# A change to a kernel

A Trainium2 kernel in Tile for eight cores. Each change is traced through the code before it is run; then its result is given, and at the end why.

## The inputs

From the reference program:

~~~python
kernel_name = 'mk_conv_preact_d2_conv_nchw192_r2_d7508c'
~~~

The reference program's inputs, by name, type and shape, before any split over the cores:

~~~text
x: bfloat16 [8, 96, 48, 48]
L0_conv_in_proj_w: bfloat16 [384, 96]
L0_conv_conv_w: bfloat16 [192, 1, 3, 3]
L0_conv_conv_b: bfloat16 [192]
L0_conv_x_proj_w: bfloat16 [4, 44, 192]
L0_conv_dt_w: bfloat16 [4, 192, 12]
L0_conv_dt_b: bfloat16 [4, 192]
L0_conv_A_logs: bfloat16 [768, 16]
L0_conv_Ds: bfloat16 [768]
L0_conv_ln_w: bfloat16 [192]
L0_conv_ln_b: bfloat16 [192]
L0_conv_out_proj_w: bfloat16 [96, 192]
L1_conv_w_qkv: bfloat16 [288, 96]
L1_conv_w_dw: bfloat16 [288, 1, 3, 3]
L1_conv_w_proj: bfloat16 [96, 96]
~~~

## The kernel

This version passes the check below. Parts that the changes do not touch are left out, as marked.

~~~python
import numpy as np
import ml_dtypes
import concourse.bass as bass
from concourse import mybir
from concourse.kernels.custom_comms import mesh
BF = mybir.dt.bfloat16
F32 = mybir.dt.float32
ALU = mybir.AluOpType
AF = mybir.ActivationFunctionType
AX = mybir.AxisListType
NB = 8
C = 96
DI = 192
H = 48
W = 48
L = H * W
TS = L // 8
OWN = DI // 8
HD = 12
SCALE = HD ** -0.5
GROUPS = [list(range(8))]
ALL8 = ("core_a", "core_b", "hbm")
KBASE = {0: 0, 2: 24, 1: 64, 3: 88}
POOL_HC = (3, 6, 9)
DEBT = 3.0
AT0 = 12.6
QK_LIMIT = 12.0
AT1 = 23.0
def input_shard_spec():
    return {
        "L0_conv_dt_w": (None, ALL8, None),
        "L0_conv_dt_b": (None, ALL8),
    }
def _tables():
    bf = ml_dtypes.bfloat16
    mask = np.zeros((8, 96, 2), np.float32)
    mask[1:, :, 0] = 1.0
    mask[:7, :, 1] = 1.0
    sel = np.zeros((128, 3, 32), np.float32)
    for p in range(128):
        for g in range(3):
            sel[p, g, 8 * g + p // 16] = 1.0
    gavg = np.zeros((96, 96), np.float32)
    for a in range(96):
        for b in range(96):
            if a // 3 == b // 3:
                gavg[a, b] = 1.0 / 3.0
    nb = np.zeros((128, 128), np.float32)
    for p in range(128):
        for q in range(128):
            if p // 32 == q // 32 and p % 32 < 24 and q % 32 < 24 and (p % 32) // 12 == (q % 32) // 12:
                nb[p, q] = 1.0
    cen = np.zeros((96, 2, 2, 96), np.float32)
    for a in range(2):
        for o in range(2):
            cen[:, a, o, :] = -1.0 / DI
            if a == o:
                cen[:, a, o, :] += np.eye(96)
    seln = np.zeros((8, 96), np.float32)
    for h in range(8):
        seln[h, 12 * h:12 * h + 12] = 1.0
    return dict(mask=mask, sel=sel.astype(bf), gavg=gavg,
                nb=nb.astype(bf), cen=cen, seln=seln.astype(bf),
                ident=np.eye(128, dtype=np.float32).astype(bf))
def kernel(tc, ins, outs):
    nc = tc.nc
    out = outs[0]
    x = ins["x"]
    pid = nc.partition_id()
    tab = {k: nc.inline_tensor(v, name="tab_" + k) for k, v in _tables().items()}
    with (
        tc.sbuf_pool(name="wts", bufs=1) as wp,
        tc.sbuf_pool(name="big", bufs=1) as bp,
        tc.tile_pool(name="dram", bufs=2, space=bass.MemoryType.DRAM) as dp,
        tc.psum_pool(name="ps", bufs=1) as pp,
    ):
        def work():
            return pp.tile([128, 512], F32, name="wk", tag="wk", bufs=2)
        TMP = {"xpd": "Br", "inw": "Cr", "cen": "dr", "xpB": "ur", "opw": "h", "wpr": "h"}
        NBUF = {"Br": 2, "Cr": 2, "dr": 2, "ur": 2, "h": 3}
        def setup_tile(name, shape, dt):
            if name in TMP:
                return bp.tile(shape, dt, name=name, tag=TMP[name], bufs=NBUF[TMP[name]])
            return wp.tile(shape, dt, name=name)
        def load(name, shape, src, dt=BF, eng=None):
            t = setup_tile(name, shape, dt)
            (eng or nc.sync).dma_start(out=t[:], in_=src)
            return t
        xo = bp.tile([96, L], BF, name="xo", tag="xxall", bufs=2)
# ... lines 90 to 103 left out
        dtb16 = wp.tile([128, 1], BF, name="dtb16")
# ... lines 105 to 107 left out
        al16 = wp.tile([128, 4, 3], BF, name="al16")
# ... lines 109 to 111 left out
        ds16 = wp.tile([96, 2, 4], BF, name="ds16")
# ... lines 113 to 119 left out
        wq = wp.tile([64, 96], BF, name="wq")
        dwq = wp.tile([64, 9], BF, name="dwq")
# ... lines 122 to 126 left out
        wpr = load("wpr", [96, 96], ins["L1_conv_w_proj"][:, :], eng=nc.gpsimd)
        nb = load("nb", [128, 128], tab["nb"][:, :])
        cen = load("cen", [96, 2, 2, 96], tab["cen"][:, :, :, :], F32)
        cenb = wp.tile([96, 2, 2, 96], BF, name="cenb")
        nc.vector.tensor_copy(cenb[:], cen[:])
        seln = load("seln", [8, 96], tab["seln"][:, :])
        def const(name, val, p=128):
            t = wp.tile([p, 1], F32, name=name)
            nc.vector.memset(t[:], val)
            return t
# ... lines 137 to 139 left out
        ones96 = wp.tile([96, 96], BF, name="ones96")
        nc.vector.memset(ones96[:], 1.0)
        def gn_coeffs(mv, ab, tagp):
            e2 = bp.tile([96, 2], F32, name="gne", tag="gne", bufs=2)
            nc.vector.tensor_mul(e2[:, 1:2], mv[:, 0:1], mv[:, 0:1])
            nc.vector.tensor_add(e2[:, 1:2], e2[:, 1:2], mv[:, 1:2])
            nc.vector.tensor_copy(e2[:, 0:1], mv[:, 0:1])
            ps = work()
            nc.tensor.matmul(ps[0:96, 0:2], gavg[:], e2[:], start=True, stop=True)
            g = bp.tile([96, 4], F32, name="gng", tag="gng", bufs=2)
# ... lines 150 to 156 left out
        st = bp.tile([96, 5, 6], F32, name="st1")
        for i in range(5):
            nc.vector.bn_stats(st[:, i, :], xo[:, 512 * i:min(512 * i + 512, L)])
        mv1 = bp.tile([96, 2], F32, name="mv1")
        nc.vector.bn_aggr(mv1[:], st[:])
        ab1 = bp.tile([96, 2], F32, name="ab1")
        gn_coeffs(mv1, ab1, "x")
        abg = wp.tile([96, 8, 2], F32, name="abg")
        mesh.tile_mesh_allgather_device(tc, abg[:], ab1[:], "R P F -> S P R F", replica_groups=GROUPS, stream="y")
        abm = wp.tile([96, 2, 8, 2], F32, name="abm")
        for e in range(2):
            nc.vector.tensor_scalar_mul(abm[:, e, :, :], abg[:], mask[:, 0, e:e + 1])
        W1T = wp.tile([96, 9, 2, 96], BF, name="W1T")
        t9 = bp.tile([96, 2, 9, 96], BF, name="t9", tag="xxall", bufs=2)
# ... lines 171 to 174 left out
        def transposes(dst2d, srcs, copy_eng):
            n = len(srcs)
            for i0 in range(0, n, 8):
                m = min(8, n - i0)
                ps = pp.tile([128, 8, 128], BF, name="tp", tag="wk", bufs=2)
                wmax = 0
                for j in range(m):
                    s = srcs[i0 + j]
                    r, cc = s.shape[0], s.shape[1]
                    wmax = r
                    nc.tensor.transpose(ps[0:cc, j, 0:r], s, ident[0:r, 0:r])
                copy_eng(dst2d[:, i0 * wmax:(i0 + m) * wmax].rearrange("p (m r) -> p m r", m=m), ps[0:96, 0:m, 0:wmax])
        def acopy(o, i):
            nc.scalar.activation(o, i, AF.Copy)
        def vcopy(o, i):
            nc.vector.tensor_copy(o, i)
        transposes(W1T[:].rearrange("p t a o -> p (t a o)"), [t9[:, a, t, :] for t in range(9) for a in range(2)], acopy)
        WzT = wp.tile([96, 2, 96], BF, name="WzT")
        transposes(WzT[:].rearrange("p a o -> p (a o)"), [inw[:, 2 + a, :] for a in range(2)], vcopy)
        cb = wp.tile([96, 2], F32, name="cb")
        nc.vector.tensor_copy(cb[:], cb16[:])
        WBC = wp.tile([96, 2, 128], BF, name="WBC")
        transposes(WBC[:].rearrange("p a o -> p (a o)"), [xpB[:, 96 * a:96 * a + 96] for a in range(2)], vcopy)
        Wdt = wp.tile([96, 2, 2, 64], BF, name="Wdt")
        nc.vector.memset(Wdt[:], 0.0)
        psd = work()
        for a in range(2):
            for o in range(2):
# ... lines 203 to 207 left out
        dtb = wp.tile([128, 1], F32, name="dtb")
        nc.vector.tensor_copy(dtb[:], dtb16[:])
        Acol = wp.tile([128, 4, 3], F32, name="Acol")
        nc.scalar.activation(Acol[:], al16[:], AF.Exp)
        nc.vector.tensor_scalar_mul(Acol[:], Acol[:], -1.0)
        dsum = wp.tile([96, 2], F32, name="dsum")
        nc.vector.tensor_reduce(dsum[:], ds16[:], axis=AX.X, op=ALU.add)
        cend = wp.tile([96, 2, 2, 96], BF, name="cend")
        for a in range(2):
            nc.vector.tensor_scalar_mul(cend[:, a, :, :], cen[:, a, :, :], dsum[:, a:a + 1])
        lnw = wp.tile([96, 2], F32, name="lnw")
        lnb = wp.tile([96, 2], F32, name="lnb")
        nc.vector.tensor_copy(lnw[:], lnw16[:])
        nc.vector.tensor_copy(lnb[:], lnb16[:])
        WoT = wp.tile([96, 2, 96], BF, name="WoT")
        transposes(WoT[:].rearrange("p a o -> p (a o)"), [opw[:, 96 * a:96 * a + 96] for a in range(2)], vcopy)
        WqT = wp.tile([96, 9, 64], BF, name="WqT")
        t9q = bp.tile([64, 9, 96], BF, name="t9q", tag="xxall", bufs=2)
# ... lines 226 to 228 left out
        WpT = wp.tile([96, 96], BF, name="WpT")
        transposes(WpT[:], [wpr[:]], vcopy)
        xnp = [wp.tile([96, 8, 52], BF, name=f"xnp{i}") for i in range(2)]
        pad2 = [wp.tile([96, 50, 52], BF, name=f"pad2{i}") for i in range(1)]
        vaug = [wp.tile([128, 18, 32], BF, name=f"vaug{i}") for i in range(2)]
        nc.gpsimd.memset(pad2[0][:], 0.0)
        qq1 = wp.tile([64, L], BF, name="qq")
        kk1 = wp.tile([64, L], BF, name="kk")
# ... lines 237 to 243 left out
        def at(t, fn, *args):
            units.append((t, len(units), fn, args))
        S = [dict() for _ in range(NB)]
        for b in range(NB):
            S[b]["qkd"] = dp.tile([128, 576], BF, name=f"qkd{b}", bufs=1)
            S[b]["vd"] = dp.tile([128, 576], BF, name=f"vd{b}", bufs=1)
            S[b]["xd"] = dp.tile([2, 96, 8, 288], BF, name=f"xd{b}", bufs=1)
            S[b]["bcd"] = dp.tile([128, L], BF, name=f"bcd{b}", bufs=1)
            S[b]["deld"] = dp.tile([128, L], BF, name=f"deld{b}", bufs=1)
            S[b]["zxd"] = dp.tile([96, 4, 288], BF, name=f"zxd{b}", bufs=1)
            S[b]["x1d"] = dp.tile([96, 288], F32, name=f"x1d{b}", bufs=1)
        chk = {}
        acc = wp.tile([128, 576], BF, name="acc")
        accm = wp.tile([128, 1], BF, name="accm")
        chk1 = wp.tile([1, 1], F32, name="chk1")
        chk8 = wp.tile([1, 8, 1], F32, name="chk8")
        chkm = wp.tile([1, 1], F32, name="chkm")
        flag = wp.tile([1, 1], mybir.dt.int32, name="flag")
        nc.gpsimd.memset(acc[:], 0.0)
        def stage1_ld(b):
            t = bp.tile([96, 8, 48], BF, name="xs", tag="xs", bufs=2)
            S[b]["xs"] = t
            nc.sync.dma_start(out=t[:, 1:7, :], in_=xr[:, b, bass.ds(pid * 6, 6), :])
            nc.sync.dma_start(out=t[:, 0:1, :], in_=xr[:, b, bass.ds((pid * 6 + 47) % 48, 1), :])
            nc.sync.dma_start(out=t[:, 7:8, :], in_=xr[:, b, bass.ds((pid * 6 + 6) % 48, 1), :])
        def stage1_x(b):
            xp, xs = xnp[b % 2], S[b]["xs"]
            nc.vector.tensor_scalar(xp[:, 1:7, 2:50], xs[:, 1:7, :], abg[:, b, 0:1], abg[:, b, 1:2], ALU.mult, ALU.add)
            nc.vector.tensor_scalar(xp[:, 0, 2:50], xs[:, 0, :], abm[:, 0, b, 0:1], abm[:, 0, b, 1:2], ALU.mult, ALU.add)
            nc.vector.tensor_scalar(xp[:, 7, 2:50], xs[:, 7, :], abm[:, 1, b, 0:1], abm[:, 1, b, 1:2], ALU.mult, ALU.add)
        def mid_xr(b):
            t = bp.tile([96, 288], BF, name="xres", tag="xres", bufs=1)
            S[b]["xres"] = t
            zxr = bp.tile([96, 4, 288], BF, name="zxr", tag="zxr", bufs=1)
            S[b]["xxs"], S[b]["z1"] = zxr[:, 0:2, :], zxr[:, 2:4, :]
            nc.sync.dma_start(out=zxr[:], in_=S[b]["zxd"][:])
            nc.sync.dma_start(out=t[:].rearrange("p (h w) -> p h w", w=48), in_=xr[:, b, bass.ds(pid * 6, 6), :])
        def stage1_cv(b, a, tts):
            D = S[b]
            if tts[0] == 0:
                D["cv", a] = s_tile() if b in (2, 4, 6) else work()
            for t in tts:
                dy, dx = t // 3, t % 3
                nc.tensor.matmul(D["cv", a][0:96, 0:288], W1T[:, t, a, :], xnp[b % 2][:, dy:dy + 6, 1 + dx:49 + dx], start=t == 0, stop=t == 8)
        def stage1(b):
            D = S[b]
            xp = xnp[b % 2]
            zx = bp.tile([96, 4, 288], BF, name="zx", tag="zx", bufs=2)
            D["zx"] = zx
            xxs, z1 = zx[:, 0:2, :], zx[:, 2:4, :]
            for a in range(2):
                nc.scalar.activation(xxs[:, a, :], D["cv", a][0:96, 0:288], AF.Gelu, bias=cb[:, a:a + 1])
            for a in range(2):
                ps = prep_ps(b)
                nc.tensor.matmul(ps[0:96, 0:288], WzT[:, a, :], xp[:, 1:7, 2:50], start=True, stop=True)
                nc.scalar.activation(z1[:, a, :], ps[0:96, 0:288], AF.Gelu)
        def stage1_st(b):
            nc.sync.dma_start(out=S[b]["zxd"][:], in_=S[b]["zx"][:])
        def prep_ps(b):
            return work() if b < 1 else s_tile()
        def stage1_cc(b):
            D = S[b]
            xxall = bp.tile([96, 8, 576], BF, name="xxall", tag="xxall", bufs=2)
            mesh.tile_mesh_allgather_device(tc, xxall[:], D["zx"][:, 0:2, :].rearrange("p a f -> p (a f)"), "R P F -> S P R F", replica_groups=GROUPS, stream="y")
            D["xxall"] = xxall
        def prep_mm(b, lo, hi, c):
            xxall = S[b]["xxall"]
            whv = xxall[:].rearrange("p t (a h w) -> p a w t h", a=2, h=6)
            ps = prep_ps(b)
            for a in range(2):
                nc.tensor.matmul(ps[0:64, 0:288], lo(a), xxall[:, c, 288 * a:288 * a + 288], start=a == 0, stop=a == 1)
                nc.tensor.matmul(ps[64:128, 0:288], hi(a), whv[:, a, 6 * c:6 * c + 6], start=a == 0, stop=a == 1)
            return ps
        def prep_delta(b, c):
            if c == 0:
                S[b]["delta"] = bp.tile([128, L], BF, name="delta", tag="delta", bufs=2)
            ps = prep_mm(b, lambda a: Wdt[:, a, 0, :], lambda a: Wdt[:, a, 1, :], c)
            nc.scalar.activation(S[b]["delta"][:, 288 * c:288 * c + 288], ps[:, 0:288], AF.Softplus, bias=dtb[:])
        def delta_st(b):
            nc.sync.dma_start(out=S[b]["deld"][:], in_=S[b]["delta"][:])
        def delta_ld(b):
            S[b]["delta"] = bp.tile([128, L], BF, name="deltar", tag="delta", bufs=2)
            nc.sync.dma_start(out=S[b]["delta"][:], in_=S[b]["deld"][:])
        def prep_xd(b):
            D = S[b]
            for a in range(2):
                nc.sync.dma_start(out=D["xd"][a], in_=D["xxall"][:, :, 288 * a:288 * a + 288])
        def prep_ul(b):
            D = S[b]
            D["ut"] = bp.tile([128, L], BF, name="ut", tag="ut", bufs=1)
            D["du"] = bp.tile([128, L], BF, name="du", tag="du", bufs=2)
            src = D["xd"][:].rearrange("a c t f -> (a c) (t f)")[bass.ds(pid * OWN, OWN), :]
            for k in range(4):
                nc.sync.dma_start(out=D["ut"][KBASE[k]:KBASE[k] + OWN, :], in_=src)
        def prep_du0(b):
            D = S[b]
            nc.vector.tensor_tensor(D["du"][0:48, :], D["delta"][0:48, :], D["ut"][0:48, :], ALU.mult)
        def prep_du1(b):
            D = S[b]
            nc.gpsimd.tensor_tensor(D["du"][64:112, :].rearrange("p (w h) -> p w h", w=48), D["delta"][64:112, :].rearrange("p (w h) -> p w h", w=48),
                                    D["ut"][64:112, :].rearrange("p (h w) -> p w h", w=48), ALU.mult)
        def prep_ubm(b, n):
            S[b]["ub", n] = prep_mm(b, lambda a: WBC[:, a, 0:64], lambda a: WBC[:, a, 64:128], n)
        def prep_ube(b, c):
            D = S[b]
            ps = D["ub", c]
            if c % 2 == 0:
                D["bcs"] = bp.tile([128, 576], BF, name="bcs", tag="bcs", bufs=2)
            nc.scalar.activation(D["bcs"][:, 288 * (c % 2):288 * (c % 2) + 288], ps[:, 0:288], AF.Copy)
            if c % 2 == 1:
                nc.sync.dma_start(out=D["bcd"][:, 288 * c - 288:288 * c + 288], in_=D["bcs"][:])
        BCOFF = {0: 0, 2: 32, 1: 64, 3: 96}
        ORD = (0, 2, 1, 3)
        def ymm(b, c, lhsT, rhs, first, last):
            g = c % 4
            nc.tensor.matmul(S[b]["y"][32 * g:32 * g + 32, c // 4, 0:288], lhsT, rhs, start=first, stop=last, tile_position=(0, 32 * g))
        def scan_load(b, i):
            D = S[b]
            k, g = ORD[i // 3], i % 3
            if g == 0:
                o = BCOFF[k]
                D["B", k] = bp.tile([128, L], BF, name="Br", tag="Br", bufs=2)
                D["C", k] = bp.tile([128, L], BF, name="Cr", tag="Cr", bufs=2)
# ... lines 367 to 369 left out
            D["dr", i] = bp.tile([128, L], BF, name="dr", tag="dr", bufs=2)
            D["ur", i] = bp.tile([128, L], BF, name="ur", tag="ur", bufs=2)
            nc.sync.dma_start(out=D["dr", i][:], in_=D["delta" if b == 0 else "deld"][r0:r0 + 8, :].unsqueeze(1).to_broadcast([8, 16, L]))
            nc.sync.dma_start(out=D["ur", i][:], in_=D["du"][r0:r0 + 8, :].unsqueeze(1).to_broadcast([8, 16, L]))
        def scan_pre(b, i):
            D = S[b]
            k, g = ORD[i // 3], i % 3
            D["dA", i] = bp.tile([128, L], F32, name="dA", tag="dA", bufs=3)
            nc.scalar.activation(D["dA", i][:], D["dr", i][:], AF.Exp, scale=Acol[:, k, g:g + 1])
            D["dB", i] = bp.tile([128, L], BF, name="dB", tag="dB", bufs=3)
            nc.gpsimd.tensor_tensor(D["dB", i][:], D["ur", i][:], D["B", k][:], ALU.mult)
        def scan_tile(b, i):
            D = S[b]
            k, g = ORD[i // 3], i % 3
            dA, dB = D["dA", i], D["dB", i]
            h = bp.tile([128, L], BF, name="h", tag="h", bufs=3)
            if k < 2:
                nc.vector.tensor_tensor_scan(h[:], dA[:], dB[:], 0.0, ALU.mult, ALU.add)
            else:
                nc.vector.tensor_tensor_scan(h[:, ::-1], dA[:, ::-1], dB[:, ::-1], 0.0, ALU.mult, ALU.add)
            D["h", i] = h
        def scan_hc(b, i):
            D = S[b]
            k, g = ORD[i // 3], i % 3
            h = D["h", i]
            eng = nc.gpsimd if i in POOL_HC else nc.vector
            eng.tensor_tensor(h[:], h[:], D["C", k][:], ALU.mult)
        def scan_y(b, i):
            D = S[b]
            k, g = ORD[i // 3], i % 3
            h = D["h", i]
            if i == 0:
                D["y"] = pp.tile([128, 2, 512], F32, name="y", tag="y", bufs=1)
            hv = h[:].rearrange("p (w h) -> p h w", w=48)
            for c in range(8):
                rhs = h[:, 288 * c:288 * c + 288] if k % 2 == 0 else hv[:, 6 * c:6 * c + 6, :]
                ymm(b, c, sel[:, g, :], rhs, i == 0, i == 11)
        def out_y(b):
            ysb = bp.tile([128, 2, 288], BF, name="ysb", tag="ysb", bufs=1)
            nc.vector.tensor_copy(ysb[:], S[b]["y"][:, :, 0:288])
            yd = dp.tile([8, OWN, 288], BF, name="yd")
            S[b]["yd"] = yd
            for a in range(4):
                nc.sync.dma_start(out=yd[:].rearrange("(e a) d f -> a d e f", a=4)[a], in_=ysb[32 * a:32 * a + 24, :, :])
        def out_cc(b):
            yr = dp.tile([8, OWN, 288], BF, name="yr")
            S[b]["yr"] = yr
            mesh.tile_mesh_alltoall_device(tc, yr[:].flatten(), S[b]["yd"][:].flatten(), "R (S c) -> S (R c)", replica_groups=GROUPS, stream="y")
        def mid_in(b):
            yin = bp.tile([96, 2, 288], BF, name="yin", tag="yin", bufs=1)
            nc.sync.dma_start(out=yin[:], in_=S[b]["yr"][:].rearrange("(a s) p f -> (s p) a f", a=2))
            S[b]["yin"] = yin
        def mid_cen(b):
            D = S[b]
            D["cy"] = bp.tile([96, 2, 288], BF, name="cy", tag="cy", bufs=1)
            D["csq"] = bp.tile([96, 2, 288], BF, name="csq", tag="csq", bufs=1)
            D["pc"] = []
            for o in range(2):
                ps = work()
                for a in range(2):
                    nc.tensor.matmul(ps[0:96, 0:288], cend[:, a, o, :], D["xxs"][:, a, :], start=a == 0, stop=False)
                for a in range(2):
                    nc.tensor.matmul(ps[0:96, 0:288], cenb[:, a, o, :], D["yin"][:, a, :], start=False, stop=a == 1)
                D["pc"].append(ps)
        def mid_csq(b):
            D = S[b]
            for o in range(2):
                nc.scalar.activation(D["csq"][:, o, :], D["pc"][o][0:96, 0:288], AF.Square)
        def mid_cy(b):
            D = S[b]
            for o in range(2):
                nc.vector.tensor_copy(D["cy"][:, o, :], D["pc"][o][0:96, 0:288])
        def mid_var(b):
            D = S[b]
            D["pv"] = ps = work()
            for a in range(2):
                nc.tensor.matmul(ps[0:96, 0:288], ones96[:], D["csq"][:, a, :], start=a == 0, stop=a == 1)
        def mid_rst(b):
            D = S[b]
            ps = D["pv"]
            var = bp.tile([96, 288], F32, name="var", tag="var", bufs=1)
            nc.scalar.activation(var[:], ps[0:96, 0:288], AF.Ln, scale=1.0 / DI, bias=eps5[0:96, :])
            D["rst"] = bp.tile([96, 288], BF, name="rst", tag="rst", bufs=1)
            nc.scalar.activation(D["rst"][:], var[:], AF.Exp, scale=-0.5)
        def mid_lt(b):
            D = S[b]
            t = bp.tile([96, 2, 288], BF, name="lt", tag="csq", bufs=1)
            D["lt"] = t
            nc.vector.tensor_tensor(t[:], D["cy"][:], D["rst"][:].unsqueeze(1).to_broadcast([96, 2, 288]), ALU.mult)
            for a in range(2):
                nc.vector.tensor_scalar(t[:, a, :], t[:, a, :], lnw[:, a:a + 1], lnb[:, a:a + 1], ALU.mult, ALU.add)
            nc.vector.tensor_mul(t[:], t[:], D["z1"])
        def mid_op(b):
            D = S[b]
            D["po"] = work()
            for a in range(2):
                nc.tensor.matmul(D["po"][0:96, 0:288], WoT[:, a, :], D["lt"][:, a, :], start=a == 0, stop=a == 1)
        def mid_x1(b):
            D = S[b]
            x1 = bp.tile([96, 288], F32, name="x1", tag="x1", bufs=2)
            D["x1"] = x1
            nc.vector.tensor_tensor(x1[:], D["po"][0:96, 0:288], D["xres"][:], ALU.add)
            x1b = bp.tile([96, 300], BF, name="x1b", tag="x1b", bufs=1)
            D["x1b"] = x1b
            nc.vector.tensor_copy(x1b[:, 0:288], x1[:])
            st1b = bp.tile([96, 6], F32, name="st1b", tag="st1b", bufs=1)
            nc.vector.bn_stats(st1b[:], x1[:])
            nc.vector.tensor_copy(x1b[:, 288:294], st1b[:])
            nc.vector.tensor_tensor(x1b[:, 294:300], st1b[:], x1b[:, 288:294], ALU.subtract)
        def mid_cc(b):
            D = S[b]
            D["x1all"] = bp.tile([96, 8, 300], BF, name="x1all", tag="oall", bufs=1)
            mesh.tile_mesh_allgather_device(tc, D["x1all"][:], D["x1b"][:], "R P F -> S P R F", replica_groups=GROUPS, stream="y")
        def mid_st(b):
            D = S[b]
            x1all = D["x1all"]
            mv = bp.tile([96, 2], F32, name="mv", tag="mv", bufs=1)
            st2 = bp.tile([96, 8, 6], F32, name="st2", tag="st2", bufs=1)
            nc.vector.tensor_tensor(st2[:], x1all[:, :, 288:294], x1all[:, :, 294:300], ALU.add)
            nc.vector.bn_aggr(mv[:], st2[:])
            e2 = bp.tile([96, 2], F32, name="gne", tag="gne", bufs=2)
            nc.vector.tensor_copy(e2[:, 0:1], mv[:, 0:1])
            nc.vector.scalar_tensor_tensor(e2[:, 1:2], mv[:, 0:1], mv[:, 0:1], mv[:, 1:2], ALU.mult, ALU.add)
            D["pg"] = work()
            nc.tensor.matmul(D["pg"][0:96, 0:2], gavg[:], e2[:], start=True, stop=True)
        def mid_gl(b):
            D = S[b]
            g = bp.tile([96, 4], F32, name="gng", tag="gng", bufs=2)
            ab = bp.tile([96, 2], F32, name="ab2", tag="ab2", bufs=2)
            D["ab"] = ab
            pg = D["pg"]
            nc.scalar.activation(g[:, 0:1], pg[0:96, 0:1], AF.Square)
            nc.scalar.activation(g[:, 1:2], g[:, 0:1], AF.Identity, bias=eps5[0:96, :], scale=-1.0)
            nc.scalar.activation(g[:, 2:3], pg[0:96, 1:2], AF.Ln, bias=g[:, 1:2])
            nc.scalar.activation(ab[:, 0:1], g[:, 2:3], AF.Exp, scale=-0.5)
        def mid_pad(b):
            D = S[b]
            ab = D["ab"]
            nc.vector.scalar_tensor_tensor(ab[:, 1:2], D["pg"][0:96, 0:1], -1.0, ab[:, 0:1], ALU.mult, ALU.mult)
            nc.vector.tensor_scalar(
                pad2[0][:, 1:49, 2:50].rearrange("p (t h) w -> p t h w", t=8),
                D["x1all"][:, :, 0:288].rearrange("p t (h w) -> p t h w", h=6),
                ab[:, 0:1], ab[:, 1:2], ALU.mult, ALU.add)
        def mid_conv(b, hh, o, tts):
            D = S[b]
            key = ("qkr", "vr")[o]
            if hh == 0 and tts[0] == 0:
                D[key] = bp.tile([128, 576], BF, name=key, tag=key, bufs=1)
            if tts[0] == 0:
                D["pcv", o, hh] = work()
            ps = D["pcv", o, hh]
            for tt in tts:
# ... lines 522 to 526 left out
        def mid_cve(b, hh, o):
            D = S[b]
            key = ("qkr", "vr")[o]
            nc.scalar.activation(D[key][:, 288 * hh:288 * hh + 288], D["pcv", o, hh][:, 0:288], AF.Copy)
            if o == 0:
                if hh == 0:
                    D["sq"] = bp.tile([128, 576], BF, name="sq", tag="sq", bufs=1)
                nc.scalar.activation(D["sq"][:, 288 * hh:288 * hh + 288], D["pcv", o, hh][:, 0:288], AF.Square)
        def mid_nb(b):
            D = S[b]
            D["pn"] = []
            for hh in range(2):
                ps = work()
                nc.tensor.matmul(ps[:, 0:288], nb[:], D["sq"][:, 288 * hh:288 * hh + 288], start=True, stop=True)
                D["pn"].append(ps)
        def mid_max(b):
            D = S[b]
            ss = bp.tile([128, 576], F32, name="ss", tag="ss", bufs=1)
            for hh in range(2):
                nc.vector.tensor_scalar_max(ss[:, 288 * hh:288 * hh + 288], D["pn"][hh][:, 0:288], 1e-24)
            nc.scalar.activation(ss[:], ss[:], AF.Ln, scale=float(2 ** 20))
            D["rs"] = bp.tile([128, 576], BF, name="rs", tag="rs", bufs=1)
            nc.scalar.activation(D["rs"][:], ss[:], AF.Exp, scale=-0.5, bias=ln20[:])
        def mid_qkn(b):
            D = S[b]
            qkn = bp.tile([128, 576], BF, name="qkn", tag="sq", bufs=1)
            nc.vector.tensor_mul(qkn[:], D["qkr"][:], D["rs"][:])
            D["qkn"] = qkn
            nc.sync.dma_start(out=D["qkd"][:], in_=qkn[:])
            nc.sync.dma_start(out=D["vd"][:], in_=D["vr"][:])
            nc.sync.dma_start(out=D["x1d"][:], in_=D["x1"][:])
        def mid_chk(b):
            t = bp.tile([128, 576], BF, name="qks", tag="rs", bufs=1)
            nc.gpsimd.tensor_tensor(t[:], S[b]["qkn"][:], S[b]["qkn"][:], ALU.mult)
            nc.gpsimd.tensor_tensor(acc[:], acc[:], t[:], ALU.add)
        def chk_red():
            nc.vector.tensor_reduce(accm[:], acc[:], axis=AX.X, op=ALU.max)
        def chk_tr():
            chk["pt"] = pp.tile([128, 8, 128], BF, name="tp", tag="wk", bufs=2)
            nc.tensor.transpose(chk["pt"][0:1, 0, :], accm[:], ident[:])
        def chk_loc():
            nc.vector.tensor_reduce(chk1[:], chk["pt"][0:1, 0, :], axis=AX.X, op=ALU.max)
        def chk_cc():
            mesh.tile_mesh_allgather_device(tc, chk8[:], chk1[:], "R P F -> S P R F", replica_groups=GROUPS, stream="y")
        def chk_flag():
            nc.vector.tensor_reduce(chkm[:], chk8[:].rearrange("p r f -> p (r f)"), axis=AX.X, op=ALU.max)
            nc.vector.tensor_scalar(flag[:], chkm[:], QK_LIMIT, None, ALU.is_gt)
        def qk_alt():
            S[7]["qq"] = bp.tile([64, L], BF, name="qq2", tag="Br", bufs=2)
            S[7]["kk"] = bp.tile([64, L], BF, name="kk2", tag="Cr", bufs=2)
            nc.gpsimd.memset(S[7]["qq"][:], -1.0)
            nc.gpsimd.memset(S[7]["kk"][:], 1.0)
        def QK(b):
            return (S[7]["qq"], S[7]["kk"]) if b == 7 and "redo" not in S[7] else (qq1, kk1)
        def mid_ld(b):
            qq, kk = QK(b)
            qkv4 = S[b]["qkd"][:].rearrange("(g c) f -> c g f", g=4)
            for r in (0, 32):
                nc.sync.dma_start(out=kk[r:r + 12, 0:2048].rearrange("p (g f) -> p g f", g=4), in_=qkv4[12:24, :, 0:512])
                nc.sync.dma_start(out=qq[r:r + 12, :].rearrange("p (g f) -> p g f", g=4), in_=qkv4[0:12, :, :])
                nc.sync.dma_start(out=kk[r:r + 12, 2048:2304].rearrange("p (g f) -> p g f", g=4), in_=qkv4[12:24, :, 512:576])
        def mid_vt(b):
            D = S[b]
            vr = D["vr"]
            psv = pp.tile([128, 5, 4, 32], BF, name="psv", tag="s" if b < 6 else "wk", bufs=3 if b < 6 else 2)
            D["psv"] = psv
            for i in range(4):
                nc.tensor.transpose(psv[:, i, :, :].rearrange("p g c -> p (g c)"), vr[:, 128 * i:128 * i + 128], ident[:])
            nc.tensor.transpose(psv[0:64, 4, :, :].rearrange("p g c -> p (g c)"), vr[:, 512:576], ident[:])
            nc.tensor.transpose(psv[64:128, 4, :, :].rearrange("p g c -> p (g c)"), vr[:, 512:576], ident[:])
        def mid_va(b):
            D = S[b]
            psv, va = D["psv"], vaug[b % 2]
            nc.vector.tensor_copy(va[:, 0:16, 0:12].rearrange("p (g i) c -> p g i c", i=4), psv[:, 0:4, :, 0:12].rearrange("p i g c -> p g i c"))
            for e in range(2):
                nc.vector.tensor_copy(va[64 * e:64 * e + 64, 16:18, 0:12], psv[64 * e:64 * e + 64, 4, e::2, 0:12])
            D["va"] = va
        def s_mm(b, s, r, mt, q0, w, o=0):
            qq, kk = QK(b)
            nc.tensor.matmul(s[:, o:o + w], kk[32 * r:32 * r + 13, 128 * mt:128 * mt + 128], qq[32 * r:32 * r + 13, q0:q0 + w],
                             start=True, stop=True, tile_position=(32 * r, 0))
        def s_exp(s):
            e = bp.tile([128, 512], BF, name="e", tag="e", bufs=4)
            nc.scalar.activation(e[:], s[:], AF.Exp, scale=SCALE)
            return e
        def s_tile():
            return pp.tile([128, 512], F32, name="s", tag="s", bufs=3)
        PAIRS = [(0, mt, c) for mt in range(18) for c in (0, 2)] + [(1, m0, 0) for m0 in range(0, 18, 4)]
        def attn_s(b, j, r):
            kind, m0, c0 = PAIRS[j]
            if kind == 0:
                s = s_tile()
                s_mm(b, s, r, m0, 512 * (c0 + r), 512)
            else:
                if m0 + 2 * r >= 18:
                    return
                s = s_tile()
                for i in range(2):
                    s_mm(b, s, r, m0 + 2 * r + i, 2048, 256, 256 * i)
            S[b]["s", j, r] = s
        def attn_e(b, j, r):
            if ("s", j, r) in S[b]:
                S[b]["e", j, r] = s_exp(S[b]["s", j, r])
        def attn_av(b, j):
            D = S[b]
            kind, m0, c0 = PAIRS[j]
            if j == 0:
                D["avd"] = dp.tile([13, L], BF, name="avd")
            if m0 == 0 and c0 == 0:
                D["av"] = pp.tile([128, 512], F32, name="av", tag="av", bufs=1)
            av, va = D["av"], D["va"]
            for r in range(2):
                if ("e", j, r) not in D:
                    continue
                e = D["e", j, r]
                if kind == 0:
                    c = c0 + r
                    for g in range(4):
                        nc.tensor.matmul(av[32 * g:32 * g + 32, 128 * c:128 * c + 128], va[:, m0, :], e[:, 128 * g:128 * g + 128],
                                         start=m0 == 0 and c == 0, stop=m0 == 17 and c == 3, tile_position=(0, 32 * g))
                else:
                    for i in range(2):
                        m = m0 + 2 * r + i
                        for g in range(4):
                            nc.tensor.matmul(av[32 * g:32 * g + 32, 0:64], va[:, m, :], e[:, 256 * i + 64 * g:256 * i + 64 * g + 64],
                                             start=m == 0, stop=m == 17, tile_position=(0, 32 * g))
        def attn_out(b, kind):
            D = S[b]
            avs = bp.tile([128, 512], BF, name="avs", tag="avs", bufs=2)
            w = (512, 64)[kind]
            nc.scalar.activation(avs[:, 0:w], D["av"][:, 0:w], AF.Copy)
            for g in range(4):
                if kind == 0:
                    nc.sync.dma_start(out=D["avd"][:, 0:2048].rearrange("p (c g f) -> p g c f", c=4, g=4)[:, g],
                                      in_=avs[32 * g:32 * g + 13, :].rearrange("p (c f) -> p c f", c=4))
                else:
                    nc.sync.dma_start(out=D["avd"][:, 2048 + 64 * g:2112 + 64 * g], in_=avs[32 * g:32 * g + 13, 0:64])
        def fin_cc(b):
            D = S[b]
            D["avr"] = dp.tile([104, 288], BF, name="avr")
            mesh.tile_mesh_alltoall_device(tc, D["avr"][:], D["avd"][:], "R p (S f) -> S (R p) f", replica_groups=GROUPS, stream="a")
        def fin_in(b):
            D = S[b]
            D["ai"] = bp.tile([96, 288], BF, name="ai", tag="ai", bufs=1)
            D["den"] = bp.tile([8, 288], BF, name="den", tag="den", bufs=1)
            av3 = D["avr"][:].rearrange("(r p) f -> r p f", r=8)
            nc.sync.dma_start(out=D["den"][:], in_=av3[:, 12, :])
            nc.sync.dma_start(out=D["ai"][:], in_=av3[:, 0:12, :])
        def fin_rd(b):
            D = S[b]
            rd = bp.tile([8, 288], F32, name="rd", tag="var", bufs=1)
            nc.scalar.activation(rd[:], D["den"][:], AF.Ln)
            rdb = bp.tile([8, 288], BF, name="rdb", tag="rdb", bufs=1)
            nc.scalar.activation(rdb[:], rd[:], AF.Exp, scale=-1.0)
            D["pf"] = work()
            nc.tensor.matmul(D["pf"][0:96, 0:288], seln[:], rdb[:], start=True, stop=True)
        def fin_ao(b):
            D = S[b]
            D["ao"] = bp.tile([96, 288], BF, name="ao", tag="ao", bufs=1)
            nc.vector.tensor_tensor(D["ao"][:], D["ai"][:], D["pf"][0:96, 0:288], ALU.mult)
        def fin_pr(b):
            D = S[b]
            D["pp"] = work()
            nc.tensor.matmul(D["pp"][0:96, 0:288], WpT[:], D["ao"][:], start=True, stop=True)
        def fin_ob(b):
            D = S[b]
            D["ob"] = bp.tile([96, 288], BF, name="ob", tag="ob", bufs=1)
            nc.vector.tensor_tensor(D["ob"][:], D["pp"][0:96, 0:288], D["x1"][:], ALU.add)
        def fin_og(b):
            D = S[b]
            D["oall"] = bp.tile([96, 8, 288], BF, name="oall", tag="oall", bufs=1)
            mesh.tile_mesh_allgather_device(tc, D["oall"][:], D["ob"][:], "R P F -> S P R F", replica_groups=GROUPS, stream="a")
        def fin_st(b):
            nc.sync.dma_start(out=out[b, :, :, :].rearrange("c h w -> c (h w)"), in_=S[b]["oall"][:].rearrange("p t f -> p (t f)"))
        def nle():
            nc.scalar.preload_act_table_set("natural_log_exp_and_others")
        UB = (1.3, 1.6, 1.9, 2.2, 2.5, 4.4, 4.7, 5.4)
        MP = (
            dict(cen=3.2, csq=3.35, cy=4.05, var=4.1, rst=4.3, lt=4.92, op=5.1, x1=5.72, cc=5.9, st=6.72, gl=7.1, pad=8.05, conv=8.1,
                 nb=9.95, max=10.72, vt=10.9, va=12.05, qkn=11.72, ld=11.8, rd=25.5, ao=26.05, pr=26.1, ob=26.92, og=27.0, fs=27.5),
            dict(cen=3.2, csq=3.35, cy=3.92, var=4.1, rst=4.3, lt=4.92, op=5.1, x1=5.72, cc=5.9, st=6.72, g=6.92, gl=7.1, pad=7.72, conv=7.9,
                 nb=9.4, max=9.92, vt=10.5, va=11.72, qkn=10.72, ld=11.5, rd=24.6, ao=25.72, pr=25.8, ob=26.72, og=26.8, fs=27.3),
            dict(cen=2.6, csq=2.7, cy=2.9, var=3.1, rst=3.2, lt=3.72, op=3.85, x1=3.92, cc=4.1, st=4.72, gl=4.95, pad=5.72, conv=5.9,
                 nb=7.55, max=7.92, vt=8.0, va=8.72, qkn=8.72, ld=8.8, rd=24.6, ao=25.72, pr=25.8, ob=26.72, og=26.8, fs=27.3),
        )
        def attn_times(b):
            m = 12.0 * b + 12.0
            a0, a1 = m + A0[b], m + A1[b]
            load = [(a0 + 0.01, DEBT if b < 6 else 0.0)]
            for q in range(NB):
                t = 12.0 * q
                load += [(t + 12 + p, w) for p, w in ((3.35, 0.6), (4.3, 0.75), (7.15, 0.3), (8.35, 0.3), (8.75, 0.3), (9.15, 0.3), (9.55, 0.3), (9.72, 1.25), (24.6, 0.7))]
                load += [(t + i - 2.0, 2.1) for i in range(12)]
                load += [(t + 12 + MP[(q >= 5) + (q >= 6)]["conv"] + 0.4 * i, 1.2) for i in range(4)]
            load = sorted(x for x in load if a0 < x[0] <= a1)
            n = len(PAIRS)
            total = sum(w for p, w in load) + n * 0.97
            rate = total / (a1 - a0)
            res, used, j = [], 0.0, 0
            steps = 440
            for i in range(steps):
                ph = a0 + (a1 - a0) * (i + 1) / steps
                while j < len(load) and load[j][0] <= ph:
                    used += load[j][1]
                    j += 1
                if len(res) < n and used + 0.97 <= rate * (ph - a0) + 0.5:
                    res.append(ph)
                    used += 0.97
            while len(res) < n:
                res.append(a1)
            return res
        GT = (-0.7, 3.4, 7.4, 11.4)
        A0 = [AT0] * NB
        A1 = [AT1] * NB
        A0[5] = 12.1
        A1[5] = 20.8
        A0[6] = 9.5
        A1[6] = 21.5
        A0[7] = 9.8
        A1[7] = 21.0
        for b in range(NB):
            t = 12.0 * b
            if b < 2:
                at(t - 29.0, stage1_ld, b)
                at(t - 27.08, stage1_x, b)
                g = t - 24.7
            else:
                g = GT[b // 2 - 1] + 0.04 * (b % 2)
                at(g - 3.8, stage1_ld, b)
                at(g - 2.9, stage1_x, b)
            for a in range(2):
                for q in range(3):
                    at(g - (0.6 if b % 2 or b < 2 else 1.0) + 0.2 * a + 0.06 * q, stage1_cv, b, a, (3 * q, 3 * q + 1, 3 * q + 2))
            at(g, stage1, b)
            at(g + 0.02, stage1_cc, b)
            at(g + 1.0, stage1_st, b)
            if b == 0:
                dt, xt, ut, un, ud = -12.65, -23.0, t - 11.8, UB, 0.0
            elif b == 1:
                dt, xt, ut, un, ud = GT[0] + 0.1, -11.0, -1.0, [-1.9 + 0.12 * n for n in range(8)], -2.0
            else:
                dt, xt = GT[b // 2] + 0.1 + 0.01 * (b % 2), g + 2.2 + 0.3 * (b % 2)
                ut, un, ud = t - 11.8, [g + 2.25 + 0.86 * (b % 2) + 0.11 * n for n in range(8)], 0.0
            for c in range(8):
                at(dt, prep_delta, b, c)
            if b == 0 or b % 2:
                at(dt + 0.01, nle)
            at(dt + 0.3, delta_st, b)
            at(xt, prep_xd, b)
            if b >= 2:
                at(t - 11.5, delta_ld, b)
            at(ut, prep_ul, b)
            for n in range(8):
                u = un[n] if b else t - 12.0 + un[n]
                at(u - (0.2 if b == 0 else 0.12), prep_ubm, b, n)
                at(u, prep_ube, b, n)
            at(t - 12 + 2.9 + ud, prep_du0, b)
            at(t - 12 + 5.02 + 2 * ud, prep_du1, b)
            for i in range(12):
                at(t + i - 3, scan_load, b, i)
                at(t + i - 2, scan_pre, b, i)
                at(t + i, scan_tile, b, i)
                at(t + i + 0.75, scan_hc, b, i)
                at(t + i + (1.6 if i in POOL_HC else 1.05), scan_y, b, i)
            m = t + 12.0
            if b == 7:
                at(m + 2.0, qk_alt)
            at(m + 0.9, out_y, b)
            at(m + 1.6, out_cc, b)
            at(m + 1.9, mid_in, b)
            at(m + 1.0, mid_xr, b)
            P = MP[(b >= 5) + (b >= 6)]
            at(m + P["cen"], mid_cen, b)
            at(m + P["csq"], mid_csq, b)
            at(m + P["cy"], mid_cy, b)
            at(m + P["var"], mid_var, b)
            at(m + P["rst"], mid_rst, b)
            at(m + P["lt"], mid_lt, b)
            at(m + P["op"], mid_op, b)
            at(m + P["x1"], mid_x1, b)
            at(m + P["cc"], mid_cc, b)
            at(m + P["st"], mid_st, b)
            at(m + P["gl"], mid_gl, b)
            at(m + P["pad"], mid_pad, b)
            for n, (o, hh) in enumerate(((0, 0), (0, 1), (1, 0), (1, 1))):
                for q in range(3):
                    at(m + P["conv"] + 0.4 * n + 0.12 * q, mid_conv, b, hh, o, (3 * q, 3 * q + 1, 3 * q + 2))
                at(m + P["conv"] + 0.4 * n + 0.45, mid_cve, b, hh, o)
            at(m + P["nb"], mid_nb, b)
            at(m + P["max"], mid_max, b)
            at(m + P["vt"], mid_vt, b)
            at(m + P["qkn"], mid_qkn, b)
            at(m + P["va"], mid_va, b)
            at(m + P["qkn"] + 0.5, mid_chk, b)
            at(m + (P["ld"] if b < 7 else 8.8), mid_ld, b)
            if b == 7:
                at(m + 9.3, chk_red)
                at(m + 9.35, chk_tr)
                at(m + 9.5, chk_loc)
                at(m + 9.6, chk_cc)
                at(m + 14.0, chk_flag)
            times = attn_times(b)
            at(times[0] - 0.2, attn_s, b, 0, 0)
            at(times[0] - 0.2, attn_s, b, 0, 1)
            for j, tt in enumerate(times):
                for r in range(2):
                    if j + 1 < len(PAIRS):
                        at(tt, attn_s, b, j + 1, r)
                    at(tt, attn_e, b, j, r)
                at(tt, attn_av, b, j)
                if j in (35, len(PAIRS) - 1):
                    at(tt, attn_out, b, int(j > 35))
            at(m + A1[b] + 0.35, fin_cc, b)
            at(m + A1[b] + 0.6, fin_in, b)
            at(m + P["rd"], fin_rd, b)
            at(m + P["ao"], fin_ao, b)
            at(m + P["pr"], fin_pr, b)
            at(m + P["ob"], fin_ob, b)
            at(m + P["og"], fin_og, b)
            at(m + P["fs"], fin_st, b)
        def redo(b):
            D = S[b]
            D["redo"] = True
            for key in [k for k in D if isinstance(k, tuple) and k[0] in ("s", "e")]:
                del D[key]
            vr = bp.tile([128, 576], BF, name="vr", tag="vr", bufs=1)
            D["vr"] = vr
            nc.sync.dma_start(out=vr[:], in_=D["vd"][:])
            x1 = bp.tile([96, 288], F32, name="x1", tag="x1", bufs=2)
            D["x1"] = x1
            nc.sync.dma_start(out=x1[:], in_=D["x1d"][:])
            mid_ld(b)
            mid_vt(b)
            mid_va(b)
            red = bp.tile([128, 18, 5], F32, name="red", tag="var", bufs=1)
            for n in range(18):
                for c in range(5):
                    ps, w = work(), (512 if c < 4 else 256)
                    nc.tensor.matmul(ps[:, 0:w], qq1[0:12, 128 * n:128 * n + 128], kk1[0:12, 512 * c:512 * c + w], start=True, stop=True)
                    nc.vector.tensor_reduce(red[:, n, c:c + 1], ps[:, 0:w], axis=AX.X, op=ALU.max)
            rmax = bp.tile([128, 18], F32, name="rmax", tag="rst", bufs=1)
            nc.vector.tensor_reduce(rmax[:], red[:], axis=AX.X, op=ALU.max)
            nmax = bp.tile([128, 18], BF, name="nmax", tag="cy", bufs=1)
            nc.vector.tensor_scalar_mul(nmax[:], rmax[:], -1.0)
            pst = pp.tile([128, 8, 128], BF, name="tp", tag="wk", bufs=2)
            nc.tensor.transpose(pst[0:18, 0, :], nmax[:], ident[:])
            nmt = bp.tile([18, 128], BF, name="nmt", tag="csq", bufs=1)
            nc.vector.tensor_copy(nmt[:], pst[0:18, 0, :])
            md = dp.tile([18, 128], BF, name="md")
            nc.sync.dma_start(out=md[:], in_=nmt[:])
            for r in (12, 44):
                nc.sync.dma_start(out=qq1[r:r + 1, :], in_=md[:].rearrange("n p -> (n p)").unsqueeze(0))
            for j in range(len(PAIRS)):
                for r in range(2):
                    attn_s(b, j, r)
                    attn_e(b, j, r)
                attn_av(b, j)
                if j in (35, len(PAIRS) - 1):
                    attn_out(b, int(j > 35))
            for f in (fin_cc, fin_in, fin_rd, fin_ao, fin_pr, fin_ob, fin_og, fin_st):
                f(b)
        ET = mybir.EngineType
        with tc.manual_schedule(engines={ET.PE, ET.Activation, ET.DVE, ET.Pool, ET.SP}):
            for t, _, fn, args in sorted(units, key=lambda u: (u[0], u[1])):
                fn(*args)
        with tc.If(nc.values_load(flag[0:1, 0:1], min_val=0, max_val=1) > 0):
            for b in range(NB):
                redo(b)
~~~

## The check

Each version is built for the chip and then run in the instruction-level simulator with its race detector on. The run must end, and the outputs must be finite and agree with the reference within bounds. A version can fail by a data race, a semaphore race, a deadlock, NaN or inf, wrong values, a read of memory that it has not written, or a refusal by the build. The simulator fills memory that was never written with NaN and refuses most reads of bytes that still belong to an earlier tile. Tile gives a tile its slot at its first write; tiles of one tag take their slots in the order in which the code first writes them, while other ready work may be reordered; a deadlock over slots is found when the kernel is built.

## Change 1, to the kernel above

~~~diff
--- before.py
+++ after.py
@@ -23,9 +23,9 @@
 KBASE = {0: 0, 2: 24, 1: 64, 3: 88}
 POOL_HC = (3, 6, 9)
 DEBT = 3.0
-AT0 = 12.6
+AT0 = 13.6
 QK_LIMIT = 12.0
-AT1 = 23.0
+AT1 = 24.0
 def input_shard_spec():
     return {
         "L0_conv_dt_w": (None, ALL8, None),
@@ -466,7 +466,7 @@
                 nc.tensor.matmul(D["po"][0:96, 0:288], WoT[:, a, :], D["lt"][:, a, :], start=a == 0, stop=a == 1)
         def mid_x1(b):
             D = S[b]
-            x1 = bp.tile([96, 288], F32, name="x1", tag="x1", bufs=2)
+            x1 = bp.tile([96, 288], F32, name="x1", tag="x1", bufs=3)
             D["x1"] = x1
             nc.vector.tensor_tensor(x1[:], D["po"][0:96, 0:288], D["xres"][:], ALU.add)
             x1b = bp.tile([96, 300], BF, name="x1b", tag="x1b", bufs=1)
@@ -678,7 +678,7 @@
             nc.scalar.activation(rd[:], D["den"][:], AF.Ln)
             rdb = bp.tile([8, 288], BF, name="rdb", tag="rdb", bufs=1)
             nc.scalar.activation(rdb[:], rd[:], AF.Exp, scale=-1.0)
-            D["pf"] = work()
+            D["pf"] = s_tile() if b < 5 else work()
             nc.tensor.matmul(D["pf"][0:96, 0:288], seln[:], rdb[:], start=True, stop=True)
         def fin_ao(b):
             D = S[b]
@@ -686,7 +686,7 @@
             nc.vector.tensor_tensor(D["ao"][:], D["ai"][:], D["pf"][0:96, 0:288], ALU.mult)
         def fin_pr(b):
             D = S[b]
-            D["pp"] = work()
+            D["pp"] = s_tile() if b < 5 else work()
             nc.tensor.matmul(D["pp"][0:96, 0:288], WpT[:], D["ao"][:], start=True, stop=True)
         def fin_ob(b):
             D = S[b]
@@ -702,8 +702,8 @@
             nc.scalar.preload_act_table_set("natural_log_exp_and_others")
         UB = (1.3, 1.6, 1.9, 2.2, 2.5, 4.4, 4.7, 5.4)
         MP = (
-            dict(cen=3.2, csq=3.35, cy=4.05, var=4.1, rst=4.3, lt=4.92, op=5.1, x1=5.72, cc=5.9, st=6.72, gl=7.1, pad=8.05, conv=8.1,
-                 nb=9.95, max=10.72, vt=10.9, va=12.05, qkn=11.72, ld=11.8, rd=25.5, ao=26.05, pr=26.1, ob=26.92, og=27.0, fs=27.5),
+            dict(cen=3.2, csq=3.35, cy=4.05, var=4.1, rst=4.3, lt=5.72, op=5.85, x1=6.72, cc=6.9, st=7.72, gl=7.9, pad=8.92, conv=9.0,
+                 nb=10.95, max=11.72, vt=11.9, va=13.05, qkn=12.92, ld=13.0, rd=26.6, ao=27.72, pr=27.75, ob=28.92, og=29.0, fs=29.5),
             dict(cen=3.2, csq=3.35, cy=3.92, var=4.1, rst=4.3, lt=4.92, op=5.1, x1=5.72, cc=5.9, st=6.72, g=6.92, gl=7.1, pad=7.72, conv=7.9,
                  nb=9.4, max=9.92, vt=10.5, va=11.72, qkn=10.72, ld=11.5, rd=24.6, ao=25.72, pr=25.8, ob=26.72, og=26.8, fs=27.3),
             dict(cen=2.6, csq=2.7, cy=2.9, var=3.1, rst=3.2, lt=3.72, op=3.85, x1=3.92, cc=4.1, st=4.72, gl=4.95, pad=5.72, conv=5.9,
@@ -735,9 +735,10 @@
             while len(res) < n:
                 res.append(a1)
             return res
-        GT = (-0.7, 3.4, 7.4, 11.4)
+        GT = (0.6, 5.3, 10.3, 15.3)
         A0 = [AT0] * NB
         A1 = [AT1] * NB
+        A1[4] = 23.3
         A0[5] = 12.1
         A1[5] = 20.8
         A0[6] = 9.5
@@ -752,21 +753,21 @@
                 g = t - 24.7
             else:
                 g = GT[b // 2 - 1] + 0.04 * (b % 2)
-                at(g - 3.8, stage1_ld, b)
+                at(g - 5.5, stage1_ld, b)
                 at(g - 2.9, stage1_x, b)
             for a in range(2):
                 for q in range(3):
                     at(g - (0.6 if b % 2 or b < 2 else 1.0) + 0.2 * a + 0.06 * q, stage1_cv, b, a, (3 * q, 3 * q + 1, 3 * q + 2))
             at(g, stage1, b)
-            at(g + 0.02, stage1_cc, b)
+            at(g + (0.02 if b < 2 else 1.8), stage1_cc, b)
             at(g + 1.0, stage1_st, b)
             if b == 0:
                 dt, xt, ut, un, ud = -12.65, -23.0, t - 11.8, UB, 0.0
             elif b == 1:
-                dt, xt, ut, un, ud = GT[0] + 0.1, -11.0, -1.0, [-1.9 + 0.12 * n for n in range(8)], -2.0
+                dt, xt, ut, un, ud = GT[0] + 0.1, -11.0, -1.0, [0.85 + 0.12 * n for n in range(8)], 0.0
             else:
-                dt, xt = GT[b // 2] + 0.1 + 0.01 * (b % 2), g + 2.2 + 0.3 * (b % 2)
-                ut, un, ud = t - 11.8, [g + 2.25 + 0.86 * (b % 2) + 0.11 * n for n in range(8)], 0.0
+                dt, xt = GT[b // 2] + 0.1 + 0.01 * (b % 2), g + 3.1 + 0.3 * (b % 2)
+                ut, un, ud = t - 11.8, [g + 3.1 + 0.86 * (b % 2) + 0.11 * n for n in range(8)], 0.0
             for c in range(8):
                 at(dt, prep_delta, b, c)
             if b == 0 or b % 2:
@@ -781,7 +782,7 @@
                 at(u - (0.2 if b == 0 else 0.12), prep_ubm, b, n)
                 at(u, prep_ube, b, n)
             at(t - 12 + 2.9 + ud, prep_du0, b)
-            at(t - 12 + 5.02 + 2 * ud, prep_du1, b)
+            at(t - 12 + (4.02 if b == 1 else 5.02), prep_du1, b)
             for i in range(12):
                 at(t + i - 3, scan_load, b, i)
                 at(t + i - 2, scan_pre, b, i)
@@ -852,7 +853,7 @@
             vr = bp.tile([128, 576], BF, name="vr", tag="vr", bufs=1)
             D["vr"] = vr
             nc.sync.dma_start(out=vr[:], in_=D["vd"][:])
-            x1 = bp.tile([96, 288], F32, name="x1", tag="x1", bufs=2)
+            x1 = bp.tile([96, 288], F32, name="x1", tag="x1", bufs=3)
             D["x1"] = x1
             nc.sync.dma_start(out=x1[:], in_=D["x1d"][:])
             mid_ld(b)
~~~

### Trace

1. The hunks in order.
   - `AT0`/`AT1` become 13.6/24.0: attention windows, hence tags "s" and "av" and the tiles `qq1`/`kk1`.
   - `x1` gets `bufs=3` (tag "x1", 1152 more bytes per partition), repeated in `redo`.
   - `D["pf"]` and `D["pp"]` move from "wk" (2 banks) to "s" (3 banks) for b<5.
   - `MP[0]` (b<=4) runs its later stages later.
   - `GT` is (0.6, 5.3, 10.3, 15.3) and `A1[4] = 23.3`.
   - `stage1_ld` moves to g-5.5 and `stage1_cc` to g+1.8 for b>=2.
   - For b=1, `prep_ubm`/`prep_ube` and `prep_du0`/`prep_du1` move. For b>=2, `xt` and `un` move.

2. Tag "xxall", 2 slots.
   - Gathers: b=1 at -12.68, b=2 at 2.4, b=3 at 2.44, b=4/5 at 7.1/7.14, b=6/7 at 12.1/12.14.
   - Last readers: b=0 `prep_ubm` at -6.8; b=1 `prep_ubm` n=7 at 1.57 (delta 0.7, xd -11); b=2 delta at 5.4; b=3 delta at 5.41; b=4/5 delta at 10.4/10.41.
   - Every reader precedes the write two batches later: 1.57<2.44, 5.41<7.14, 10.41<12.14. The first readers at 3.58 follow the gather at 2.4.

3. Tags "xs", "zx" and the tiles `xnp`.
   - `xs`: b=4 loads at -0.2, after `stage1_x(2)` at -2.3; b=6 loads at 4.8, after 2.4.
   - `xnp[0]` is rewritten at 2.4, after `stage1(2)` at 0.6, and at 7.4, after 5.3.
   - `zx`: b=4 is written at 5.3, after the b=2 gather at 2.4. These close by order.

4. Tag "delta", 2 slots, is tighter. `D["delta" if b == 0 else "deld"]` keeps delta(0) live until `scan_load(0,11)` at 8.0.
   - delta(1) is written at 0.7 and last read by `prep_du1(1)` at 4.02, before delta(2) at 5.4.
   - Does delta(3) at 5.41 deadlock? It needs delta(2), last read by `delta_st` at 5.70 on SP. SP has no unit between 5.41 and 5.70; its earlier ones (`scan_load(0,8)` at 5.0, stores of `prep_ube(3)` up to 5.37) depend on earlier work only. ACT waits, SP proceeds, and the wait ends.

5. The same tag later: `delta_ld(2)` at 12.5 is live to `prep_du1(2)` at 17.02, and now delta(6) at 15.4 and delta(7) at 15.41 fall inside that span. Could delta(7) be tied to the slot of the reloaded delta(2)?
   - That would close a loop: `delta_st(7)` on SP at 15.71 stands before `scan_load(1,7)` at 16.0, which Pool needs at 17.0, before 17.02.
   - But a tile takes whichever slot is free at its first write. delta(6) ends with `delta_st(6)` at 15.70, ahead of 15.71 on SP, and SP has nothing in 15.41 to 15.70. delta(7) takes that slot.
   - This reading is firm, because fixed rotation would already stop the earlier kernel: delta(2) would wait for delta(0), read until 8.0 on the SP queue that first carries `delta_st(2)`.

6. Tag "s" in preparation. `stage1_cv(4)` holds two tiles from 4.3 and 4.5 until `stage1(4)` at 5.3, while `prep_ubm(3,n)` runs at 4.48+0.11n and its reader at 4.60+0.11n.
   - At 4.59, `prep_ubm(3,1)` wants a fourth bank. It waits for `prep_ube(3,0)` on ACT at 4.60.
   - That ACT read depends on a matmul already issued, and nothing before it on ACT needs the waiting matmul. The wait ends.
   - `stage1_cv(6)` at 9.3 against `prep_ube(5)` up to 10.07 has the same form. `stage1` reads both convolution tiles before asking for its next banks.

7. Tag "s" in attention with the new `pf`/`pp`. For b, `fin_rd` is at 12b+38.6, `fin_ao` 39.72, `fin_pr` 39.75, `fin_ob` 40.92; attention of b+1 runs from 37.6 to 48 on the same base.
   - One bank is held and two remain. `attn_s(j+1,0)` then waits for the exponential of (j,0), an ACT instruction that needs nothing later from PE.
   - `psv` for b+1 is read at 37.05, before 38.6. For b=5, `mid_vt` is at 82.5 and `mid_va` at 83.72, clear of `fin_rd(3)` (74.6 to 76.92) and `fin_rd(4)` (86.6).
   - Both new tiles are written by TensorE with `start=True` and read by VectorE as the only PSUM input; the other operand is in SBUF. Legal, and one bank each.

8. Tag "wk" under the new `MP[0]`: `pc` 3.2 to 4.05, `pv` 4.1 to 4.3, `po` 5.85 to 6.72, `pg` 7.72 to 8.92, convolutions 9.0 to 10.65, `pn` 10.95 to 11.72. At most two are live. The finish of b falls at 2.6 to 4.92 of b+2's middle, and it no longer uses "wk" for b<5.

9. Shared attention tiles. `mid_ld(b)` at m+13.0 follows the end of b-1's attention at m+12. For b=5 it is 83.5 against 60+23.3=83.3. `mid_qkn` (12.92) precedes `mid_ld` (13.0), and `mid_va` (13.05) precedes attention at 13.6. "av" has one slot: attention 4 ends at 83.3 and attention 5 starts at 84.1.

10. `x1`: x1(4) is read by `fin_ob(4)` at 88.92, but `mid_x1(6)` writes at 87.92. Three slots hold x1(4), x1(5) and x1(6). x1(7) at 99.92 comes after 88.92.

11. Tag "oall", `bufs=1`, shared by `x1all` and `oall`. For b=4 the gather is now at 89.0 and the store at 89.5; `x1all(6)` is written at 88.1, read by `mid_st` at 88.72 and by `mid_pad` at 89.72. Does the gather at 89.0 wait for a read that waits for it?
    - `mid_pad(6)` on DVE needs `mid_gl(6)` (88.95) and the gather at 88.1, both earlier.
    - DVE before it has `scan_tile(7,5)` at 89.0, whose dA and dB come from 87.0 and whose `h` slot ends with `scan_y(7,2)` at 87.05.
    - None of that comes after 89.0 on any other queue. SP stalls at `fin_st(4)`, and `scan_load(7,9)` at 90 is only delayed. It costs time and forms no loop. The mesh gather's own signals are not printed.

12. `ut` for b=1 is loaded at -1.0, after `prep_du1(0)` at -6.98; `prep_du0(1)` at 2.9 has delta from 0.7; `du` is read from 9.0. `bcd` of b=1 is complete by 1.69. The `rd` tile (tag "var") is consumed within `fin_rd`. Space grows by 1152 bytes; a sum of the large printed tiles stays some KiB under the roughly 208 KiB the Trainium skill gives as usable, and left-out lines prevent an exact total.

13. No order is broken by the printed lines. The riskiest new access is the oall(4) gather inside the life of `x1all(6)`; `at(m + P["pad"], mid_pad, b)` closes it, since that reader needs only work from before 89.0. Next is delta(7), closed by `delta_st(6)` at 15.70. The remaining risk is a slot deadlock at one of these crossings. The forecast is a pass.

Verdict before the run: it passes the check (chance of passing: 80 in 100).

### Result

The version passed the check.

## Why change 1 passed

A near version deadlocked:

~~~text
concourse.bass_interp.DeadlockException: Deadlock detected!
Tile x1_9211 (needed by I-9212, InstTensorTensor from kernel.py::471) is waiting for a slot of tag 'x1' (without tag= or offset=, a tile's tag is its name) of pool 'big' (bufs=2); all of that tag's slots are held by x1_6803, x1_7984.
If the tiles on a line above must be live at the same time, raise bufs= for their tag or give some of them another tag.
Core 0, ins I-9214, InstTensorCopy from kernel.py::474 deadlocked waiting for instruction I-9212, InstTensorTensor from kernel.py::471 to complete in instruction I-9214
[cut]
~~~

From that version to this one:

~~~diff
--- before.py
+++ after.py
@@ -467,5 +467,5 @@
         def mid_x1(b):
             D = S[b]
-            x1 = bp.tile([96, 288], F32, name="x1", tag="x1", bufs=2)
+            x1 = bp.tile([96, 288], F32, name="x1", tag="x1", bufs=3)
             D["x1"] = x1
             nc.vector.tensor_tensor(x1[:], D["po"][0:96, 0:288], D["xres"][:], ALU.add)
@@ -854,5 +854,5 @@
             D["vr"] = vr
             nc.sync.dma_start(out=vr[:], in_=D["vd"][:])
-            x1 = bp.tile([96, 288], F32, name="x1", tag="x1", bufs=2)
+            x1 = bp.tile([96, 288], F32, name="x1", tag="x1", bufs=3)
             D["x1"] = x1
             nc.sync.dma_start(out=x1[:], in_=D["x1d"][:])
~~~

The place most easily broken is tag `x1`. `fin_ob(b)` still reads `D["x1"]`, and change 1 moves it in `MP[0]` from `ob=26.92` to `ob=28.92`. For b=4 (m=60) that is 88.92 instead of 86.92. `mid_x1(6)` (m=84, `x1=3.92`) writes at 87.92, and x1(5), written at 77.72, lives until `fin_ob(5)` at 98.72. So three tiles are live at 87.92, where the earlier kernel had two: its x1(4) died at 86.92.

With `bufs=2`, `mid_x1(6)` on VectorE waits for x1(4)'s slot, while the reader that frees it, `fin_ob(4)`, stands later on the same engine in `tc.manual_schedule`. That is a cycle. `bufs=3` breaks it. x1(7), at 99.92, finds x1(4) released.

The near version's message fits: x1_9211 waits for a slot of tag 'x1' (bufs=2) held by x1_6803 and x1_7984, and a copy behind it is stuck. The message gives no batch numbers; b=6 waiting on 4 and 5 is likely, and it is the only crossing the times give. The rule, that a tile needs a free slot of its tag at its first write, is stated with the check and confirmed by the message; the times come from the code.

On a chip. No chip run of this version is shown, and a pass in the simulator leaves that open.

The trace in hindsight. Step 10 decided it: its three times recount correctly and name the tiles the near version lacked room for.

Step 7, "attention of b+1 runs from 37.6 to 48", is false for two of the five batches: for b=3 it ends at 47.3 (83.3), for b=4 it spans 36.1 to 44.8 (84.1 to 92.8). Step 13, "that reader needs only work from before 89.0": `scan_tile(7,5)`, at 89.0, precedes `mid_pad(6)` on VectorE, though its inputs come earlier, as step 11 shows.

Step 11 rested on unprinted mesh signals and step 12's space on left-out lines; the pass settles both for the simulator, as it does the slot choice in step 5. Step 13 ranked oall and delta first and left out x1, which broke in the near version.

To carry over. When a change delays a tile's last reader in a manually ordered schedule, count the tiles of its tag live at each later first write, especially where batches use different timing tables. If the count exceeds `bufs` and the freeing reader stands later on the same engine, the build deadlocks.
